# Attention phase: two-stage Q/K ring, row maxima computed two query blocks ahead, max rows copied by the Scalar engine

A Trainium2 kernel in raw Bass, reviewed for correctness before it was run.

## The reference

~~~python
import numpy as np
import jax
import jax.numpy as jnp
def _softmax(x, axis=-1):
    return jax.nn.softmax(x, axis=axis)
def _gelu(x):
    return jax.nn.gelu(x, approximate=True)
def _silu(x):
    return jax.nn.silu(x)
def _sigmoid(x):
    return jax.nn.sigmoid(x)
def _layernorm(x, axis=-1, eps=1e-05):
    m = jnp.mean(x, axis=axis, keepdims=True)
    v = jnp.var(x, axis=axis, keepdims=True)
    return (x - m) / jnp.sqrt(v + eps)
def _scatter_add(tgt, idx, src, axis=0):
    return tgt.at[idx].add(src)
def _segment_sum(src, seg, n):
    return jax.ops.segment_sum(src, seg, n)
kernel_name = 'mk_prb_d1_jaxref_r4_5b9f2b'
def setup_inputs(seed: int=0):
    np.random.seed(seed)
    _w = jnp.asarray
    def _L0_attn_setup():
        import jax, jax.numpy as jnp
        import numpy as np
        HIDDEN = 256
        HEADS = 16
        HEAD_DIM = HIDDEN // HEADS
        SCALE = HEAD_DIM ** (-0.5)
        key = jax.random.key(seed)
        ks = jax.random.split(key, 9)
        init = 1.0 / np.sqrt(HIDDEN)
        hidden_states = jax.random.normal(ks[0], (8, 256, HIDDEN), dtype=jnp.float32)
        def lin(k):
            kw, kb = jax.random.split(k)
            W = jax.random.uniform(kw, (HIDDEN, HIDDEN), jnp.float32, -init, init)
            b = jax.random.uniform(kb, (HIDDEN,), jnp.float32, -init, init)
            return (W, b)
        Wq, bq = lin(ks[1])
        Wk, bk = lin(ks[2])
        Wv, bv = lin(ks[3])
        Wo, bo = lin(ks[4])
        return {'hidden_states': hidden_states, 'Wq': Wq, 'bq': bq, 'Wk': Wk, 'bk': bk, 'Wv': Wv, 'bv': bv, 'Wo': Wo, 'bo': bo}
    _L0_attn_in = _L0_attn_setup()
    def _L0_ffn_setup():
        import jax, jax.numpy as jnp
        import numpy as np
        import math
        GOLDEN_CENTER = 1.0 / math.e
        GOLDEN_LOWER = 0.5 - math.log(4.0 / 3.0)
        GOLDEN_UPPER = 0.5
        B, T, D = (4, 512, 256)
        E = 8
        I = 1024 // (E // 2)
        def _routing_weights(x, Wr, temperature):
            inh = jax.nn.sigmoid(x @ Wr / temperature)
            in_zone = (inh >= GOLDEN_LOWER) & (inh <= GOLDEN_UPPER)
            dist = jnp.abs(inh - GOLDEN_CENTER)
            w = jnp.exp(-dist / 0.1) * in_zone.astype(x.dtype)
            wsum = w.sum(axis=-1, keepdims=True)
            no_expert = wsum < 1e-08
            fb = jnp.exp(-dist / 0.3)
            _, top2 = jax.lax.top_k(fb, 2)
            fb_mask = jax.nn.one_hot(top2, E, dtype=x.dtype).sum(axis=-2)
            fb_w = fb * fb_mask
            fb_w = fb_w / jnp.clip(fb_w.sum(axis=-1, keepdims=True), 1e-08)
            w = jnp.where(no_expert, fb_w, w)
            wsum = w.sum(axis=-1, keepdims=True)
            return w / jnp.clip(wsum, 1e-08)
        key = jax.random.key(seed)
        k = jax.random.split(key, 6)
        s_d = 1.0 / math.sqrt(D)
        s_i = 1.0 / math.sqrt(I)
        return {'x': jax.random.normal(k[0], (B, T, D), jnp.float32), 'Wg': jax.random.normal(k[1], (E, D, I), jnp.float32) * s_d, 'Wu': jax.random.normal(k[2], (E, D, I), jnp.float32) * s_d, 'Wd': jax.random.normal(k[3], (E, I, D), jnp.float32) * s_i, 'Wr': jax.random.normal(k[4], (D, E), jnp.float32) * s_d, 'temperature': jnp.ones((1,), jnp.float32)}
    _L0_ffn_in = _L0_ffn_setup()
    _d = {'L0_attn_hidden_states': _L0_attn_in['hidden_states'], 'L0_attn_Wq': _L0_attn_in['Wq'], 'L0_attn_bq': _L0_attn_in['bq'], 'L0_attn_Wk': _L0_attn_in['Wk'], 'L0_attn_bk': _L0_attn_in['bk'], 'L0_attn_Wv': _L0_attn_in['Wv'], 'L0_attn_bv': _L0_attn_in['bv'], 'L0_attn_Wo': _L0_attn_in['Wo'], 'L0_attn_bo': _L0_attn_in['bo'], 'L0_ffn_Wg': _L0_ffn_in['Wg'], 'L0_ffn_Wu': _L0_ffn_in['Wu'], 'L0_ffn_Wd': _L0_ffn_in['Wd'], 'L0_ffn_Wr': _L0_ffn_in['Wr'], 'L0_ffn_temperature': _L0_ffn_in['temperature']}
    _x0 = _d['L0_attn_hidden_states']
    _d['L0_attn_hidden_states'] = jax.random.normal(jax.random.fold_in(jax.random.key(seed), 1), (2, 4096, 256), dtype=_x0.dtype)
    del _x0
    return _d
def reference(L0_attn_hidden_states, L0_attn_Wq, L0_attn_bq, L0_attn_Wk, L0_attn_bk, L0_attn_Wv, L0_attn_bv, L0_attn_Wo, L0_attn_bo, L0_ffn_Wg, L0_ffn_Wu, L0_ffn_Wd, L0_ffn_Wr, L0_ffn_temperature):
    def _L0_attn_ref(hidden_states, Wq, bq, Wk, bk, Wv, bv, Wo, bo):
        import jax, jax.numpy as jnp
        import numpy as np
        HIDDEN = 256
        HEADS = 16
        HEAD_DIM = HIDDEN // HEADS
        SCALE = HEAD_DIM ** (-0.5)
        b, s, d = hidden_states.shape
        q = (hidden_states @ Wq.T + bq).reshape(b, s, HEADS, HEAD_DIM)
        k = (hidden_states @ Wk.T + bk).reshape(b, s, HEADS, HEAD_DIM)
        v = (hidden_states @ Wv.T + bv).reshape(b, s, HEADS, HEAD_DIM)
        q = q * SCALE
        scores = jnp.einsum('bqhd,bkhd->bhqk', q, k)
        probs = jax.nn.softmax(scores.astype(jnp.float32), axis=-1).astype(scores.dtype)
        out = jnp.einsum('bhqk,bkhd->bqhd', probs, v).reshape(b, s, d)
        return out @ Wo.T + bo
    def _L0_ffn_ref(x, Wg, Wu, Wd, Wr, temperature):
        import jax, jax.numpy as jnp
        import numpy as np
        import math
        GOLDEN_CENTER = 1.0 / math.e
        GOLDEN_LOWER = 0.5 - math.log(4.0 / 3.0)
        GOLDEN_UPPER = 0.5
        B, T, D = (4, 512, 256)
        E = 8
        I = 1024 // (E // 2)
        def _routing_weights(x, Wr, temperature):
            inh = jax.nn.sigmoid(x @ Wr / temperature)
            in_zone = (inh >= GOLDEN_LOWER) & (inh <= GOLDEN_UPPER)
            dist = jnp.abs(inh - GOLDEN_CENTER)
            w = jnp.exp(-dist / 0.1) * in_zone.astype(x.dtype)
            wsum = w.sum(axis=-1, keepdims=True)
            no_expert = wsum < 1e-08
            fb = jnp.exp(-dist / 0.3)
            _, top2 = jax.lax.top_k(fb, 2)
            fb_mask = jax.nn.one_hot(top2, E, dtype=x.dtype).sum(axis=-2)
            fb_w = fb * fb_mask
            fb_w = fb_w / jnp.clip(fb_w.sum(axis=-1, keepdims=True), 1e-08)
            w = jnp.where(no_expert, fb_w, w)
            wsum = w.sum(axis=-1, keepdims=True)
            return w / jnp.clip(wsum, 1e-08)
        weights = _routing_weights(x, Wr, temperature)
        gate = jnp.einsum('btd,edi->beti', x, Wg)
        up = jnp.einsum('btd,edi->beti', x, Wu)
        h = jax.nn.silu(gate) * up
        e_out = jnp.einsum('beti,eid->betd', h, Wd)
        out = jnp.einsum('bte,betd->btd', weights, e_out)
        return out
    x = L0_attn_hidden_states
    xn = _layernorm(x, axis=-1)
    x = x + _L0_attn_ref(xn, L0_attn_Wq, L0_attn_bq, L0_attn_Wk, L0_attn_bk, L0_attn_Wv, L0_attn_bv, L0_attn_Wo, L0_attn_bo) + _L0_ffn_ref(xn, L0_ffn_Wg, L0_ffn_Wu, L0_ffn_Wd, L0_ffn_Wr, L0_ffn_temperature)
    return x
_drawn_inputs = setup_inputs
def setup_inputs(seed=0):
    import zlib
    import numpy as np
    out = dict(_drawn_inputs(seed))
    spreads = {}
    factors = {'L0_attn_Wq': 8.0,
     'L0_attn_bq': 8.0,
     'L0_attn_Wk': 8.0,
     'L0_attn_bk': 64.0,
     'L0_attn_Wv': 6.714,
     'L0_attn_bv': 2.761,
     'L0_attn_bo': 3.59}
    for name, (base, spread) in spreads.items():
        noise = np.random.default_rng([zlib.crc32(name.encode()), seed]).standard_normal(out[name].shape)
        drawn = base * np.exp(spread * noise) if base else spread * noise
        out[name] = jnp.asarray(drawn.astype(out[name].dtype))
    for name, factor in factors.items():
        out[name] = (out[name] * factor).astype(out[name].dtype)
    return out
~~~

## The kernel before

This version passed the check below.

Parts that the change does not touch are left out, as marked.

~~~python
import concourse.bass as bass
from concourse import mybir
from contextlib import ExitStack
F32 = mybir.dt.float32
BF16 = mybir.dt.bfloat16
F32R = mybir.dt.float32r
ALU = mybir.AluOpType
ACT = mybir.ActivationFunctionType
AX = mybir.AxisListType
P = 128
B, S, D = 2, 4096, 256
H, HD = 16, 16
E, FI = 8, 256
TOK = B * S
KC = D // P
GT = 512
NG = TOK // GT
TPG = GT // P
NT = TOK // P
HEADS = B * H
QB = S // GT
KB = S // P
QUAD = 4
QUADS = KB // QUAD
MAXW = 1024
MAXU = S // MAXW
UNITS = TPG * MAXU
PAIRS = ((0, 0), (0, 1), (1, 0), (1, 1), (0, 2), (2, 0))
ROWS = len(PAIRS) * HD
ROWSM = ROWS + 2
VC = 32
PRING = 2 * QUAD
SCALE = HD ** -0.5
EPS = 1e-5
CENTER, LOWER, UPPER = 0.36787944117144233, 0.5 - 0.28768207245178085, 0.5
TINY = 1e-8
DMA = 16
def tools(nc, ctx):
    def sb(name, shape, dt):
        return ctx.enter_context(nc.sbuf_tensor(name, shape, dt))
    def pb(name, shape, dt):
        return ctx.enter_context(nc.psum_tensor(name, shape, dt))
    def sem(name):
        return ctx.enter_context(nc.semaphore(name))
    return sb, pb, sem
def wait_alone(engine, sem, value, passed):
    engine.wait_ge(sem, value)
    engine.sem_inc(passed, 1)
def product(nc, out, lhs, rhs, low_low=False):
    terms = [(a, b) for k in range(len(lhs)) for a, b in ((0, 0), (0, 1), (1, 0)) + (((1, 1),) if low_low else ())]
    terms = [(k, a, b) for k in range(len(lhs)) for a, b in terms[:len(terms) // len(lhs)]]
# ... lines 52 to 54 left out
def setup_phase(nc, a, c):
    with ExitStack() as ctx:
# ... lines 57 to 73 left out
        experts = ("Wg", "Wu", "Wd")
        def load_experts(engine, n):
            engine.dma_start(raw[n][:, :, :, :], a[experts[n]].rearrange("e (c p) i -> p e c i", p=P)).then_inc(s_raw[n], DMA)
        @block.sync
        def _(sp):
            for n, name in enumerate(("Wq", "Wk", "Wv", "Wo")):
                sp.dma_start(wnat[:, n, :, :], a[name].rearrange("(c p) i -> p c i", p=P)).then_inc(s_w, DMA)
            sp.dma_start(bq[:, :], a["bq"].rearrange("(c p) -> p c", p=P), allow_slow_non_contiguous=True).then_inc(s_small, DMA)
            sp.dma_start(c.bk[:, :], a["bk"].rearrange("(c p) -> p c", p=P), allow_slow_non_contiguous=True).then_inc(s_small, DMA)
            sp.dma_start(c.bv[:, :], a["bv"].partition_broadcast(P)).then_inc(s_small, DMA)
            sp.dma_start(c.bo[:, :], a["bo"].partition_broadcast(P)).then_inc(s_small, DMA)
# ... lines 85 to 109 left out
        @block.scalar
        def _(act):
            for n in range(3):
                load_experts(act, n)
            for u in range(3 * KC):
                act.wait_ge(s_t, u + 1)
                nc.scalar.activation(c.wT[u // KC][0][:, u % KC, :], psT[u % 2][:, 0:D], ACT.Identity).then_inc(s_high, 1)
            for n in range(3):
                act.wait_ge(s_raw[n], DMA)
                for e0 in (0, E // 2):
                    nc.scalar.activation(c.experts[0][:, n, e0:e0 + E // 2, :, :], raw[n][:, e0:e0 + E // 2, :, :], ACT.Identity).then_inc(s_ehigh, 1)
        @block.vector
        def _(dve):
# ... lines 123 to 146 left out
MISC = (("x", 0, "dve"), ("x", 1, "dve"), ("route", 0, "dve"), ("q", 0, "act"), ("q", 1, "act"),
        ("k", 0, "act"), ("k", 1, "act"), ("v", 0, "dve"), ("v", 1, "dve"))
MISC_AFTER = {1: (0, 1), 2: (2,), 3: (3, 4), 5: (5, 6), 7: (7, 8)}
MISC_ACT = sum(m[2] == "act" for m in MISC)
MISC_DVE = len(MISC) - MISC_ACT
SPLITS = 2 * KC
LINKS = 25
def emptied(n):
    return sum(m[2] == MISC[n][2] for m in MISC[:n + 1])
def token_phase(nc, a, c):
    with ExitStack() as ctx:
# ... lines 158 to 165 left out
        gated = [sb(f"gated{i}", [P, GT], F32) for i in range(2)]
        hraw = [sb(f"hraw{i}", [P, GT], F32) for i in range(2)]
        hid = [[sb(f"hid{i}{hl}", [P, KC, GT], F32R) for hl in range(2)] for i in range(2)]
        v_sb = [sb(f"v_sb{i}", [P, 2, D], F32) for i in range(2)]
        stats = sb("stats", [P, TPG, 6], F32)
# ... lines 171 to 177 left out
        misc = [pb(f"misc{i}", [P, 512], F32) for i in range(2)]
        gate = [pb(f"gate{i}", [P, GT], F32) for i in range(2)]
        up = [pb(f"up{i}", [P, GT], F32) for i in range(2)]
        down = [pb(f"down{i}", [P, 2, D], F32) for i in range(2)]
        x_loaded = [sem(f"x_loaded{i}") for i in range(2)]
# ... lines 183 to 205 left out
        vchain = sem("vector_chain")
        passed = sem("passed")
        block = ctx.enter_context(nc.Block())
        def rolled(engine, before, body):
            before()
            with engine.Fori(0, NG // 2 - 1) as gg:
                body(2 * gg, 0, False, True)
                body(2 * gg + 1, 1, False, True)
            body(NG - 2, 0, False, False)
            body(NG - 1, 1, True, False)
        def tokens_of(dram, g):
            return dram[bass.ds(g * GT, GT), :].rearrange("(t p) d -> p t d", p=P)
        @block.sync
        def _(sp):
            def load(g, par):
                sp.dma_start(x_in[par][:, :, :], tokens_of(a["x"], g)).then_inc(x_loaded[par], DMA)
            def store_parts(g):
                for u in range(SPLITS):
                    w, half = divmod(u, KC)
                    wait_alone(sp, parts_ready, g * SPLITS + u + 1 + 2, passed)
                    sp.dma_start(c.parts_d[w, :, half * P:(half + 1) * P, bass.ds(g * GT, GT)].rearrange("r p t -> p r t"),
                                 part[u % 2][:, :, :]).then_inc(parts_stored[u % 2], DMA)
            def store_v(g):
                for i in range(2):
                    wait_alone(sp, misc_dve, g * MISC_DVE + emptied(len(MISC) - 2 + i), passed)
                    sp.dma_start(c.v_d[bass.ds(g * GT + 2 * i * P, 2 * P), :].rearrange("(t p) d -> p t d", p=P),
                                 v_sb[i][:, :, :]).then_inc(v_stored[i], DMA)
            def before():
                for i in range(2):
                    sp.sem_inc(base_stored[i], DMA)
                    sp.sem_inc(parts_stored[i], DMA)
                    sp.sem_inc(v_stored[i], DMA)
                load(0, 0)
                load(1, 1)
                store_parts(0)
                store_v(0)
            def body(g, par, last, more):
                if more:
                    sp.wait_ge(xn_done, g + 1)
                    wait_alone(sp, base_init, g + 1, passed)
                    load(g + 2, par)
                if not last:
                    store_parts(g + 1)
                    store_v(g + 1)
                wait_alone(sp, down_used, (g + 1) * E * 2 + 2, passed)
                sp.dma_start(tokens_of(c.base_d, g), base[par][:, :, :]).then_inc(base_stored[par], DMA)
            rolled(sp, before, body)
            for i in range(2):
                sp.wait_ge(base_stored[i], (NG // 2 + 1) * DMA)
                sp.wait_ge(parts_stored[i], (SPLITS // 2 * NG + 1) * DMA)
                sp.wait_ge(v_stored[i], (NG + 1) * DMA)
        def pieces(pair, c0=0, cols=None):
            return [[v[:, k, c0:c0 + cols if cols else None] for v in pair] for k in range(KC)]
        def tile_of(pair, t):
            return pieces(pair, t * P, P)
        @block.tensor
        def _(pe):
            def misc_unit(g, par, n, first):
                kind, i, _ = MISC[n]
                if n >= 2:
                    prev = n - 2
                    pe.wait_ge(misc_act if MISC[prev][2] == "act" else misc_dve,
                               g * (MISC_ACT if MISC[prev][2] == "act" else MISC_DVE) + emptied(prev))
                elif not first:
                    pe.wait_ge(misc_dve, (g - 1) * MISC_DVE + emptied(len(MISC) - 2 + n))
                bank = misc[(par * len(MISC) + n) % 2]
# ... lines 272 to 275 left out
                elif kind == "route":
                    pe.wait_ge(misc_dve, g * MISC_DVE + KC)
                    for t in range(TPG):
                        last = product(nc, bank[:, t * E:(t + 1) * E], tile_of(xT[par], t), pieces(c.wr), low_low=True)
                elif kind in "qk":
                    last = product(nc, bank[:, :], pieces(c.wT["qk".index(kind)], i * P, P), pieces(xT[par]))
                else:
                    for j in range(2):
                        last = product(nc, bank[:, j * D:(j + 1) * D], tile_of(xT[par], 2 * i + j), pieces(c.wT[2]))
# ... lines 285 to 302 left out
            def before():
                for n in range(len(MISC)):
                    misc_unit(0, 0, n, True)
            def body(g, par, last, more):
                for e in range(E):
                    gate_up(g, par, e)
                    if e:
                        down_proj(g, e - 1)
                    if not last:
                        for n in MISC_AFTER.get(e, ()):
                            misc_unit(g + 1, 1 - par, n, False)
                down_proj(g, E - 1)
            rolled(pe, before, body)
        @block.scalar
        def _(act):
            def root(g):
                act.wait_ge(stats_done, g + 1)
                nc.scalar.activation(std[:, :], mv[:, :, 1], ACT.Sqrt, bias=c.eps[:, 0:1]).then_inc(std_done, 1)
            def misc_unit(g, par, n):
                kind, i, _ = MISC[n]
                if kind == "route":
                    act.wait_ge(misc_dve, g * MISC_DVE + emptied(n))
                    nc.scalar.activation(rt[:, 1, :, :], rt[:, 0, :, :], ACT.Exp, scale=-1.0).then_inc(exp_given, 1)
                    act.wait_ge(dist_ready, g + 1)
                    nc.scalar.activation(rt[:, 6, :, :], rt[:, 5, :, :], ACT.Exp, scale=-1.0 / 0.1).then_inc(exp_given, 1)
                    nc.scalar.activation(rt[:, 7, :, :], rt[:, 5, :, :], ACT.Exp, scale=-1.0 / 0.3).then_inc(exp_given, 1)
                    return
                if kind == "v":
                    return
                act.wait_ge(misc_full, g * len(MISC) + n + 1)
                bank = misc[(par * len(MISC) + n) % 2]
                if kind == "x":
                    nc.scalar.activation(xT[par][0][:, i, :], bank[:, :], ACT.Identity).then_inc(xh_ready, 1)
                    return
                u = (0 if kind == "q" else KC) + i
                bias, scale = (c.bqs, SCALE) if kind == "q" else (c.bk, 1.0)
                act.wait_ge(rest_ready, g * SPLITS + u + 1)
                nc.scalar.activation(full[u % 2][:, :], bank[:, :], ACT.Identity, bias=bias[:, i:i + 1], scale=scale)
                act.wait_ge(parts_stored[u % 2], (g * (SPLITS // 2) + u // 2 + 1) * DMA)
                nc.scalar.activation(part[u % 2][:, 0, :], bank[:, :], ACT.Identity, bias=bias[:, i:i + 1],
                                     scale=scale).then_inc(misc_act, 1)
            def before():
# ... lines 345 to 347 left out
            def body(g, par, last, more):
                for e in range(E):
                    for half in range(KC):
                        act.wait_ge(gu_full, (g * E + e) * KC + half + 1)
                        nc.scalar.activation(gated[half][:, :], gate[half][:, :], ACT.Silu).then_inc(silu_done, 1)
                    for half in range(KC):
                        act.wait_ge(hid_ready, (g * E + e) * KC + half + 1 + 2)
                        nc.scalar.activation(hid[e % 2][0][:, half, :], hraw[half][:, :], ACT.Identity).then_inc(hh_ready, 1)
                    if not last:
                        if e == 0:
                            root(g + 1)
                        for n in MISC_AFTER.get(e, ()):
                            misc_unit(g + 1, 1 - par, n)
            rolled(act, before, body)
        @block.gpsimd
        def _(pool):
# ... lines 364 to 369 left out
            def misc_unit(g, n):
                kind, i, _ = MISC[n]
                if kind in ("q", "k"):
                    u = (0 if kind == "q" else KC) + i
                    wait_alone(pool, rest_ready, g * SPLITS + u + 1 + 2, passed)
                    nc.gpsimd.tensor_copy(part[u % 2][:, 1, :], rest[u % 2][:, :]).then_inc(second_ready, 1)
                    pool.wait_ge(second_ready, g * SPLITS + u + 1)
# ... lines 377 to 384 left out
            def body(g, par, last, more):
                for e in range(E):
                    for half in range(KC):
                        pool.wait_ge(hh_ready, (g * E + e) * KC + half + 1)
                        nc.gpsimd.tensor_tensor(hid[e % 2][1][:, half, :], hraw[half][:, :], hid[e % 2][0][:, half, :],
                                                ALU.subtract).then_inc(hl_ready, 1)
                    if not last:
                        if e == 0:
                            base_start(g + 1, 1 - par)
# ... lines 394 to 397 left out
        def _(dve):
# ... lines 399 to 401 left out
            def norm(g, par, first):
# ... lines 403 to 405 left out
                ins.then_inc(vchain, 1)
                wait_alone(dve, vchain, g * LINKS + 1, passed)
                for t in range(TPG):
                    ins = nc.vector.bn_aggr(mv[:, t, :], stats[:, t, :])
                ins.then_inc(stats_done, 1)
                dve.wait_ge(std_done, g + 1)
                step(nc.vector.reciprocal(rstd[:, :], std[:, :]), vchain, g * LINKS + 2)
                if not first:
                    dve.wait_ge(misc_dve, (g - 1) * MISC_DVE + KC)
                for t in range(TPG):
# ... lines 416 to 465 left out
            def misc_unit(g, par, n):
# ... lines 467 to 476 left out
                elif kind in ("q", "k"):
                    u = (0 if kind == "q" else KC) + i
                    dve.wait_ge(misc_act, g * MISC_ACT + emptied(n))
                    dve.wait_ge(parts_ready, g * SPLITS + u + 1)
# ... lines 481 to 500 left out
            def before():
                dve.sem_inc(rest_ready, 2)
                dve.sem_inc(hid_ready, 2)
                dve.sem_inc(down_used, 2)
                norm(0, 0, True)
                for n in range(len(MISC)):
                    misc_unit(0, 0, n)
            def body(g, par, last, more):
                for e in range(E):
                    for half in range(KC):
                        dve.wait_ge(silu_done, (g * E + e) * KC + half + 1)
                        dve.wait_ge(hl_ready, (g * E + e) * KC + half + 1)
                        nc.vector.tensor_tensor(hraw[half][:, :], gated[half][:, :], up[half][:, :], ALU.mult).then_inc(hid_ready, 1)
                    if e:
                        add_expert(g, par, e - 1)
                    if not last:
                        if e == 0:
                            norm(g + 1, 1 - par, False)
                        for n in MISC_AFTER.get(e, ()):
                            misc_unit(g + 1, 1 - par, n)
                add_expert(g, par, E - 1)
            rolled(dve, before, body)
def attention_phase(nc, a, c):
    with ExitStack() as ctx:
        sb, pb, sem = tools(nc, ctx)
        RING = 3
        kr = sb("kr", [P, RING * S], BF16)
        qr = sb("qr", [P, RING * S], BF16)
        pr = sb("pr", [P, PRING, GT], F32)
        v_all = sb("v_all", [P, NT, D], F32)
        vst = [sb(f"vst{i}", [P, KB - QUAD, VC], F32) for i in range(2)]
        vtail = sb("vtail", [P, QUAD, VC], F32)
        oT = sb("oT", [P, GT], F32)
        mx = sb("mx", [P, TPG, MAXU], F32)
        nm = sb("nm", [P, TPG], F32)
        nmp = sb("nmp", [P, TPG, 2], BF16)
        osum = sb("osum", [P, TPG, HD + 1], F32)
        rden = sb("rden", [P, TPG], F32)
        sc = [pb(f"sc{i}", [P, MAXW], F32) for i in range(2)]
        st = [pb(f"st{i}", [P, GT], F32) for i in range(2)]
        pv = pb("pv", [P, GT], F32)
        post = pb("post", [P, GT], F32)
        loaded = [sem(f"loaded{i}") for i in range(2)]
        v_loaded = sem("v_loaded")
        v_cols = sem("v_columns_set")
        ones_set = sem("ones_set")
        sc_full = sem("sc_full")
        sc_read = sem("sc_read")
        nmp_ready = sem("nmp_ready")
        mt_full = sem("mt_full")
        m_rows = sem("m_rows")
        st_full = sem("st_full")
        exp_done = sem("exp_done")
        pv_done = sem("pv_done")
        pv_read = sem("pv_read")
        o_full = sem("o_full")
        o_read = sem("o_read")
        v_ready = sem("v_ready")
        vt_ready = sem("vt_ready")
        passed = sem("passed_a")
        max_chain, out_chain = sem("max_chain"), sem("out_chain")
        LOADS = 2 * len(PAIRS)
        block = ctx.enter_context(nc.Block())
        def rolled(engine, slot):
            slot(0, 0, 0, False, False, True)
            with engine.Fori(1, QB) as qb:
                slot(0, qb, 0, True, True, True)
            with engine.Fori(0, HEADS // 2 - 1) as i:
                with engine.Fori(0, QB) as qb:
                    slot(2 * i + 1, qb, 1, True, True, True)
                with engine.Fori(0, QB) as qb:
                    slot(2 * i + 2, qb, 0, True, True, True)
            slot(HEADS - 1, 0, 1, True, True, False)
            with engine.Fori(1, QB) as qb:
                slot(HEADS - 1, qb, 1, True, False, False)
        def ring(stage):
            return (stage % RING) * S
        @block.sync
        def _(sp):
            def load(n, par):
                h, tok = n % H, (n // H) * S
                for w, dst in ((0, qr), (1, kr)):
                    for i, pair in enumerate(PAIRS):
                        sp.dma_start(dst[i * HD:(i + 1) * HD, bass.ds(ring(n), S)],
                                     c.parts_d[w, pair[w], bass.ds(h * HD, HD), bass.ds(tok, S)]).then_inc(loaded[par], DMA)
            def reload(n, par):
                wait_alone(sp, st_full, (n - RING + 1) * QB * KB, passed)
                load(n, par)
            load(0, 0)
            sp.dma_start(v_all[:, :, :], c.v_d.rearrange("(t p) d -> p t d", p=P)).then_inc(v_loaded, DMA)
            load(1, 1)
            sp.wait_ge(loaded[0], LOADS * DMA)
            load(2, 0)
            with sp.Fori(0, (HEADS - RING - 1) // 2) as i:
                reload(2 * i + RING, 1)
                reload(2 * i + RING + 1, 0)
            reload(HEADS - 1, 1)
        @block.gpsimd
        def _(pool):
            def v_of(n, k0, k1):
                return v_all[:, bass.ds((n // H) * KB + k0, k1 - k0), bass.ds((n % H) * HD, HD)]
            def tail(n):
                nc.gpsimd.tensor_copy(vtail[:, :, 0:HD], v_of(n, KB - QUAD, KB)).then_inc(vt_ready, 1)
            def main(n, par):
                nc.gpsimd.tensor_copy(vst[par][:, :, 0:HD], v_of(n, 0, KB - QUAD)).then_inc(v_ready, 1)
            for v in (vst[0], vst[1], vtail):
                nc.gpsimd.memset(v[:, :, HD:HD + 1], 1.0).then_inc(v_cols, 1)
                nc.gpsimd.memset(v[:, :, HD + 1:VC], 0.0).then_inc(v_cols, 1)
            pool.wait_ge(v_loaded, DMA)
            main(0, 0)
            tail(0)
            main(1, 1)
            def stage(n, par):
                wait_alone(pool, pv_done, n * QB * QUADS + 2, passed)
                tail(n)
                main(n + 1, 1 - par)
            with pool.Fori(0, HEADS // 2 - 1) as i:
                stage(2 * i + 1, 1)
                stage(2 * i + 2, 0)
            pool.wait_ge(pv_done, (HEADS - 1) * QB * QUADS + 2)
            tail(HEADS - 1)
        @block.tensor
        def _(pe):
            def max_unit(stage, qb, u):
                t, k = divmod(u, MAXU)
                n = (stage * QB + qb) * UNITS + u
                pe.wait_ge(sc_read, n + 1)
                for j in range(MAXW // GT):
                    last = nc.tensor.matmul(sc[u % 2][:, j * GT:(j + 1) * GT],
                                            qr[0:ROWS, bass.ds(ring(stage) + qb * GT + t * P, P)],
                                            kr[0:ROWS, bass.ds(ring(stage) + k * MAXW + j * GT, GT)], start=True, stop=True)
                last.then_inc(sc_full, 1)
            def max_rows(n):
                pe.wait_ge(nmp_ready, n + 1)
                for t in range(TPG):
                    last = nc.tensor.matmul(post[ROWS:ROWSM, t * P:(t + 1) * P], nmp[:, t, :], c.identb[:, :], start=True, stop=True)
                last.then_inc(mt_full, 1)
            def scores(stage, qb, kb):
                n = (stage * QB + qb) * KB + kb
                pe.wait_ge(exp_done, n + 1)
                nc.tensor.matmul(st[kb % 2][:, :], kr[0:ROWSM, bass.ds(ring(stage) + kb * P, P)],
                                 qr[0:ROWSM, bass.ds(ring(stage) + qb * GT, GT)], start=True, stop=True).then_inc(st_full, 1)
            def times_v(quad, v, exps):
                pe.wait_ge(exp_done, exps + 2)
                for j in range(QUAD):
                    last = nc.tensor.matmul(pv[VC * j:VC * (j + 1), :], v[:, j, :], pr[:, (quad % 2) * QUAD + j, :],
                                            start=(quad == 0), stop=(quad == QUADS - 1))
                last.then_inc(pv_done, 1)
            def out_back(s):
                pe.wait_ge(pv_read, s + 1)
                for t in range(TPG):
                    last = nc.tensor.transpose(post[:, t * P:(t + 1) * P], oT[:, t * P:(t + 1) * P], c.ident[:, :])
                last.then_inc(o_full, 1)
            pe.sem_inc(pv_done, 2)
            pe.wait_ge(v_cols, 6)
            pe.wait_ge(ones_set, 1)
            pe.wait_ge(loaded[0], LOADS * DMA)
            with pe.Fori(0, QB) as qb:
                for u in range(UNITS):
                    max_unit(0, qb, u)
                max_rows(qb)
            def slot(stage, qb, par, pending_out, pending_max, maxima):
                s = stage * QB + qb
                pe.wait_ge(m_rows, s + 1)
                if maxima:
                    pe.wait_ge(loaded[1 - par], ((stage + 1) // 2 + 1) * LOADS * DMA)
                for quad in range(QUADS):
                    scores(stage, qb, 4 * quad)
                    scores(stage, qb, 4 * quad + 1)
                    if maxima:
                        max_unit(stage + 1, qb, 2 * quad)
                        max_unit(stage + 1, qb, 2 * quad + 1)
                    scores(stage, qb, 4 * quad + 2)
                    scores(stage, qb, 4 * quad + 3)
                    if quad == 0 and pending_out:
                        pe.wait_ge(vt_ready, (s - 1) // QB + 1)
                        times_v(QUADS - 1, vtail, s * KB)
                    if quad == 1:
                        pe.wait_ge(v_ready, stage + 1)
                        if pending_out:
                            pe.wait_ge(pv_read, s)
                    if quad:
                        times_v(quad - 1, vst[par][:, (quad - 1) * QUAD:quad * QUAD, :], s * KB + quad * QUAD)
                    if quad == 2 and pending_out:
                        if pending_max:
                            pe.wait_ge(m_rows, s + QB - 1)
                        else:
                            pe.wait_ge(m_rows, HEADS * QB)
                            pe.wait_ge(o_read, s - 1)
                        out_back(s - 1)
                    if quad == 4 and pending_max:
                        pe.wait_ge(o_read, s)
                        max_rows(s + QB - 1)
            rolled(pe, slot)
            pe.wait_ge(vt_ready, HEADS)
            times_v(QUADS - 1, vtail, HEADS * QB * KB)
            pe.wait_ge(o_read, HEADS * QB - 1)
            out_back(HEADS * QB - 1)
        @block.scalar
        def _(act):
            act.sem_inc(exp_done, 2)
            def sums_read(s):
                act.wait_ge(pv_done, (s + 1) * QUADS + 2)
                nc.scalar.activation(oT[:, :], pv[:, :], ACT.Identity).then_inc(pv_read, 1)
            def slot(stage, qb, par, pending_out, pending_max, maxima):
                s = stage * QB + qb
                for kb in range(KB):
                    if kb % QUAD == 0:
                        act.wait_ge(pv_done, s * QUADS + kb // QUAD + 1)
                    act.wait_ge(st_full, s * KB + kb + 1)
                    nc.scalar.activation(pr[:, kb % PRING, :], st[kb % 2][:, :], ACT.Exp).then_inc(exp_done, 1)
                    if kb == QUAD and pending_out:
                        sums_read(s - 1)
            rolled(act, slot)
            sums_read(HEADS * QB - 1)
        @block.vector
        def _(dve):
            dve.sem_inc(sc_read, 2)
            dve.sem_inc(out_chain, 1)
            nc.vector.memset(kr[ROWS:ROWSM, :], 1.0).then_inc(ones_set, 1)
            def step(instruction, s, value):
                instruction.then_inc(s, 1)
                dve.wait_ge(s, value)
            def max_unit(n, u):
                dve.wait_ge(sc_full, n * UNITS + u + 1)
                nc.vector.reduce_max(mx[:, u // MAXU, u % MAXU:u % MAXU + 1], sc[u % 2][:, :], AX.X).then_inc(sc_read, 1)
            def maxima_done(n):
                dve.wait_ge(sc_read, (n + 1) * UNITS + 2)
                step(nc.vector.tensor_reduce(nm[:, :], mx[:, :, :], AX.X, ALU.max, negate=True), max_chain, 2 * n + 1)
                step(nc.vector.tensor_copy(nmp[:, :, 0], nm[:, :]), max_chain, 2 * n + 2)
                nc.vector.tensor_tensor(nmp[:, :, 1], nm[:, :], nmp[:, :, 0], ALU.subtract).then_inc(nmp_ready, 1)
            def rows_kept(n):
                dve.wait_ge(mt_full, n + 1)
                nc.vector.tensor_copy(qr[ROWS:ROWSM, bass.ds(ring(n // QB) + (n % QB) * GT, GT)],
                                      post[ROWS:ROWSM, :]).then_inc(m_rows, 1)
            def output_kept(s):
                stage, qb = s // QB, s % QB
                dve.wait_ge(out_chain, 2 * s + 1)
                dve.wait_ge(o_full, s + 1)
                o = post[:, :].rearrange("p (t j v) -> p t v j", t=TPG, v=VC)[:, :, 0:HD + 1, :]
                step(nc.vector.tensor_reduce(osum[:, :, :], o, AX.X, ALU.add), o_read, s + 1)
                step(nc.vector.reciprocal(rden[:, :], osum[:, :, HD]), out_chain, 2 * s + 2)
                nc.vector.tensor_tensor(c.attn[:, bass.ds((stage // H) * KB + qb * TPG, TPG), bass.ds((stage % H) * HD, HD)],
                                        osum[:, :, 0:HD], rden[:, :].unsqueeze(2).broadcast_to([P, TPG, HD]),
                                        ALU.mult).then_inc(out_chain, 1)
            with dve.Fori(0, QB) as qb:
                for u in range(UNITS):
                    max_unit(qb, u)
                maxima_done(qb)
                rows_kept(qb)
            def slot(stage, qb, par, pending_out, pending_max, maxima):
                s = stage * QB + qb
                for quad in range(QUADS):
                    if maxima:
                        max_unit(s + QB, 2 * quad)
                        max_unit(s + QB, 2 * quad + 1)
                    if quad == 2 and pending_out:
                        output_kept(s - 1)
                    if quad == 4 and pending_max:
                        rows_kept(s + QB - 1)
                if maxima:
                    maxima_done(s + QB)
            rolled(dve, slot)
            output_kept(HEADS * QB - 1)
def output_phase(nc, a, c):
    with ExitStack() as ctx:
        sb, pb, sem = tools(nc, ctx)
        base = [sb(f"o_base{i}", [P, TPG, D], F32) for i in range(2)]
        att = [sb(f"att{i}", [P, TPG, D], F32) for i in range(2)]
        attT = [sb(f"attT{i}", [P, KC, GT], F32) for i in range(2)]
        tp = [[pb(f"tp{i}{k}", [P, GT], F32) for k in range(KC)] for i in range(2)]
        ob = [[pb(f"ob{i}{k}", [P, 2, D], F32) for k in range(2)] for i in range(2)]
        passed = sem("passed_o")
        base_in = [sem(f"base_in{i}") for i in range(2)]
        stored = [sem(f"stored{i}") for i in range(2)]
        att_ready = sem("att_ready")
        tp_full = sem("tp_full")
        attT_ready = sem("attT_ready")
        ob_full = sem("ob_full")
        sum_ready = sem("sum_ready")
        block = ctx.enter_context(nc.Block())
        def tokens_of(dram, g):
            return dram[bass.ds(g * GT, GT), :].rearrange("(t p) d -> p t d", p=P)
        def rolled(engine, body):
            with engine.Fori(0, NG // 2 - 1) as gg:
                body(2 * gg, 0, True)
                body(2 * gg + 1, 1, True)
            body(NG - 2, 0, True)
            body(NG - 1, 1, False)
        @block.sync
        def _(sp):
            def load(g, par):
                wait_alone(sp, stored[par], (g // 2 + 1) * DMA, passed)
                sp.dma_start(base[par][:, :, :], tokens_of(c.base_d, g)).then_inc(base_in[par], DMA)
            def body(g, par, more):
                if more:
                    load(g + 1, 1 - par)
                wait_alone(sp, sum_ready, g + 1 + 2, passed)
                sp.dma_start(tokens_of(a["out"], g), base[par][:, :, :]).then_inc(stored[par], DMA)
            sp.sem_inc(stored[0], DMA)
            sp.sem_inc(stored[1], DMA)
            load(0, 0)
            rolled(sp, body)
            for i in range(2):
                sp.wait_ge(stored[i], (NG // 2 + 1) * DMA)
        @block.gpsimd
        def _(pool):
            def body(g, par, more):
                wait_alone(pool, attT_ready, g * KC + 2, passed)
                nc.gpsimd.tensor_copy(att[par][:, :, :], c.attn[:, bass.ds(g * TPG, TPG), :]).then_inc(att_ready, 1)
            rolled(pool, body)
        @block.tensor
# ... lines 813 to 832 left out
        @block.scalar
        def _(act):
            def body(g, par, more):
                for k in range(KC):
                    act.wait_ge(tp_full, g * KC + k + 1)
                    if k == 0:
                        act.wait_ge(sum_ready, g + 1)
                    nc.scalar.activation(attT[par][:, k, :], tp[par][k][:, :], ACT.Identity).then_inc(attT_ready, 1)
            act.sem_inc(attT_ready, 4)
            rolled(act, body)
        @block.vector
        def _(dve):
# ... lines 845 to 854 left out
def layer(nc, x, Wq, bq, Wk, bk, Wv, bv, Wo, bo, Wg, Wu, Wd, Wr, temperature, out):
# ... lines 856 to 858 left out
    c.parts_d = nc.dram_tensor("parts_d", (2, 3, D, TOK), BF16, kind="Internal").ap()
    c.base_d = nc.dram_tensor("base_d", (TOK, D), F32, kind="Internal").ap()
    c.v_d = nc.dram_tensor("v_d", (TOK, D), F32, kind="Internal").ap()
    with ExitStack() as ctx:
# ... lines 863 to 865 left out
        c.woT = sb("woT", [P, KC, D], F32)
        with ExitStack() as early_ctx:
            sb, _, _ = tools(nc, early_ctx)
            c.experts = [sb(f"experts{hl}", [P, 3, E, KC, FI], F32R) for hl in range(2)]
# ... lines 870 to 877 left out
        c.attn = ctx.enter_context(nc.sbuf_tensor("attn", [P, NT, D], F32))
        attention_phase(nc, a, c)
        output_phase(nc, a, c)
_INS = ["L0_attn_hidden_states", "L0_attn_Wq", "L0_attn_bq", "L0_attn_Wk", "L0_attn_bk", "L0_attn_Wv", "L0_attn_bv", "L0_attn_Wo",
        "L0_attn_bo", "L0_ffn_Wg", "L0_ffn_Wu", "L0_ffn_Wd", "L0_ffn_Wr", "L0_ffn_temperature"]
def kernel(**inputs):
    import numpy as _np
    import concourse.bacc as _bacc
    from concourse.bass_utils import run_bass_kernel_spmd as _run
    nc = _bacc.Bacc("TRN2", target_bir_lowering=False, num_devices=1)
    arrays, args = {}, []
    for name in _INS:
        arr = _np.ascontiguousarray(inputs[name])
        arrays[f"in_{name}"] = arr
        args.append(nc.dram_tensor(f"in_{name}", arr.shape, mybir.dt.from_np(arr.dtype), kind="ExternalInput").ap())
    args.append(nc.dram_tensor("out_0", (B, S, D), F32, kind="ExternalOutput").ap())
# ... lines 894 to 896 left out
~~~

## The change

The attention phase kept three heads of Q and K on chip because row maxima were computed a whole head ahead of the scores. The new version computes them only `LEAD = 2` query blocks ahead, so a ring of two heads is enough and one `loaded` semaphore replaces the pair. The transposed negative maxima for block `s + 1` are formed in slot `s`, and the copy into `qr[ROWS:ROWSM]` moves from the Vector engine to the Scalar engine. The running sums are also read one key block earlier, and several waits on the shared `post` bank become unnecessary.

~~~diff
--- before.py
+++ after.py
@@ -522,9 +522,9 @@
             rolled(dve, before, body)
 def attention_phase(nc, a, c):
     with ExitStack() as ctx:
         sb, pb, sem = tools(nc, ctx)
-        RING = 3
+        RING = 2
         kr = sb("kr", [P, RING * S], BF16)
         qr = sb("qr", [P, RING * S], BF16)
         pr = sb("pr", [P, PRING, GT], F32)
         v_all = sb("v_all", [P, NT, D], F32)
@@ -539,9 +539,9 @@
         sc = [pb(f"sc{i}", [P, MAXW], F32) for i in range(2)]
         st = [pb(f"st{i}", [P, GT], F32) for i in range(2)]
         pv = pb("pv", [P, GT], F32)
         post = pb("post", [P, GT], F32)
-        loaded = [sem(f"loaded{i}") for i in range(2)]
+        loaded = sem("loaded")
         v_loaded = sem("v_loaded")
         v_cols = sem("v_columns_set")
         ones_set = sem("ones_set")
         sc_full = sem("sc_full")
@@ -559,43 +559,41 @@
         vt_ready = sem("vt_ready")
         passed = sem("passed_a")
         max_chain, out_chain = sem("max_chain"), sem("out_chain")
         LOADS = 2 * len(PAIRS)
+        LEAD = 2
         block = ctx.enter_context(nc.Block())
         def rolled(engine, slot):
-            slot(0, 0, 0, False, False, True)
+            slot(0, 0, 0, False, True, True)
             with engine.Fori(1, QB) as qb:
                 slot(0, qb, 0, True, True, True)
             with engine.Fori(0, HEADS // 2 - 1) as i:
                 with engine.Fori(0, QB) as qb:
                     slot(2 * i + 1, qb, 1, True, True, True)
                 with engine.Fori(0, QB) as qb:
                     slot(2 * i + 2, qb, 0, True, True, True)
-            slot(HEADS - 1, 0, 1, True, True, False)
-            with engine.Fori(1, QB) as qb:
-                slot(HEADS - 1, qb, 1, True, False, False)
+            with engine.Fori(0, QB - LEAD) as qb:
+                slot(HEADS - 1, qb, 1, True, True, True)
+            slot(HEADS - 1, QB - 2, 1, True, True, False)
+            slot(HEADS - 1, QB - 1, 1, True, False, False)
         def ring(stage):
             return (stage % RING) * S
         @block.sync
         def _(sp):
-            def load(n, par):
+            def load(n):
                 h, tok = n % H, (n // H) * S
                 for w, dst in ((0, qr), (1, kr)):
                     for i, pair in enumerate(PAIRS):
                         sp.dma_start(dst[i * HD:(i + 1) * HD, bass.ds(ring(n), S)],
-                                     c.parts_d[w, pair[w], bass.ds(h * HD, HD), bass.ds(tok, S)]).then_inc(loaded[par], DMA)
-            def reload(n, par):
+                                     c.parts_d[w, pair[w], bass.ds(h * HD, HD), bass.ds(tok, S)]).then_inc(loaded, DMA)
+            load(0)
+            sp.dma_start(v_all[:, :, :], c.v_d.rearrange("(t p) d -> p t d", p=P)).then_inc(v_loaded, DMA)
+            sp.wait_ge(loaded, LOADS * DMA)
+            load(1)
+            with sp.Fori(RING, HEADS) as n:
+                wait_alone(sp, loaded, n * LOADS * DMA, passed)
                 wait_alone(sp, st_full, (n - RING + 1) * QB * KB, passed)
-                load(n, par)
-            load(0, 0)
-            sp.dma_start(v_all[:, :, :], c.v_d.rearrange("(t p) d -> p t d", p=P)).then_inc(v_loaded, DMA)
-            load(1, 1)
-            sp.wait_ge(loaded[0], LOADS * DMA)
-            load(2, 0)
-            with sp.Fori(0, (HEADS - RING - 1) // 2) as i:
-                reload(2 * i + RING, 1)
-                reload(2 * i + RING + 1, 0)
-            reload(HEADS - 1, 1)
+                load(n)
         @block.gpsimd
         def _(pool):
             def v_of(n, k0, k1):
                 return v_all[:, bass.ds((n // H) * KB + k0, k1 - k0), bass.ds((n % H) * HD, HD)]
@@ -620,12 +618,12 @@
             pool.wait_ge(pv_done, (HEADS - 1) * QB * QUADS + 2)
             tail(HEADS - 1)
         @block.tensor
         def _(pe):
-            def max_unit(stage, qb, u):
+            def max_unit(n, u):
                 t, k = divmod(u, MAXU)
-                n = (stage * QB + qb) * UNITS + u
-                pe.wait_ge(sc_read, n + 1)
+                stage, qb = n // QB, n % QB
+                pe.wait_ge(sc_read, n * UNITS + u + 1)
                 for j in range(MAXW // GT):
                     last = nc.tensor.matmul(sc[u % 2][:, j * GT:(j + 1) * GT],
                                             qr[0:ROWS, bass.ds(ring(stage) + qb * GT + t * P, P)],
                                             kr[0:ROWS, bass.ds(ring(stage) + k * MAXW + j * GT, GT)], start=True, stop=True)
@@ -653,24 +651,24 @@
                 last.then_inc(o_full, 1)
             pe.sem_inc(pv_done, 2)
             pe.wait_ge(v_cols, 6)
             pe.wait_ge(ones_set, 1)
-            pe.wait_ge(loaded[0], LOADS * DMA)
-            with pe.Fori(0, QB) as qb:
+            pe.wait_ge(loaded, LOADS * DMA)
+            for n in range(LEAD):
                 for u in range(UNITS):
-                    max_unit(0, qb, u)
-                max_rows(qb)
+                    max_unit(n, u)
+            max_rows(0)
             def slot(stage, qb, par, pending_out, pending_max, maxima):
                 s = stage * QB + qb
                 pe.wait_ge(m_rows, s + 1)
                 if maxima:
-                    pe.wait_ge(loaded[1 - par], ((stage + 1) // 2 + 1) * LOADS * DMA)
+                    pe.wait_ge(loaded, ((s + LEAD) // QB + 1) * LOADS * DMA)
                 for quad in range(QUADS):
                     scores(stage, qb, 4 * quad)
                     scores(stage, qb, 4 * quad + 1)
                     if maxima:
-                        max_unit(stage + 1, qb, 2 * quad)
-                        max_unit(stage + 1, qb, 2 * quad + 1)
+                        max_unit(s + LEAD, 2 * quad)
+                        max_unit(s + LEAD, 2 * quad + 1)
                     scores(stage, qb, 4 * quad + 2)
                     scores(stage, qb, 4 * quad + 3)
                     if quad == 0 and pending_out:
                         pe.wait_ge(vt_ready, (s - 1) // QB + 1)
@@ -681,17 +679,13 @@
                             pe.wait_ge(pv_read, s)
                     if quad:
                         times_v(quad - 1, vst[par][:, (quad - 1) * QUAD:quad * QUAD, :], s * KB + quad * QUAD)
                     if quad == 2 and pending_out:
-                        if pending_max:
-                            pe.wait_ge(m_rows, s + QB - 1)
-                        else:
-                            pe.wait_ge(m_rows, HEADS * QB)
-                            pe.wait_ge(o_read, s - 1)
                         out_back(s - 1)
                     if quad == 4 and pending_max:
-                        pe.wait_ge(o_read, s)
-                        max_rows(s + QB - 1)
+                        if pending_out:
+                            pe.wait_ge(o_read, s)
+                        max_rows(s + 1)
             rolled(pe, slot)
             pe.wait_ge(vt_ready, HEADS)
             times_v(QUADS - 1, vtail, HEADS * QB * KB)
             pe.wait_ge(o_read, HEADS * QB - 1)
@@ -701,17 +695,24 @@
             act.sem_inc(exp_done, 2)
             def sums_read(s):
                 act.wait_ge(pv_done, (s + 1) * QUADS + 2)
                 nc.scalar.activation(oT[:, :], pv[:, :], ACT.Identity).then_inc(pv_read, 1)
+            def rows_kept(n):
+                act.wait_ge(mt_full, n + 1)
+                nc.scalar.activation(qr[ROWS:ROWSM, bass.ds(ring(n // QB) + (n % QB) * GT, GT)],
+                                     post[ROWS:ROWSM, :], ACT.Identity).then_inc(m_rows, 1)
+            rows_kept(0)
             def slot(stage, qb, par, pending_out, pending_max, maxima):
                 s = stage * QB + qb
                 for kb in range(KB):
                     if kb % QUAD == 0:
                         act.wait_ge(pv_done, s * QUADS + kb // QUAD + 1)
                     act.wait_ge(st_full, s * KB + kb + 1)
                     nc.scalar.activation(pr[:, kb % PRING, :], st[kb % 2][:, :], ACT.Exp).then_inc(exp_done, 1)
-                    if kb == QUAD and pending_out:
+                    if kb == QUAD - 1 and pending_out:
                         sums_read(s - 1)
+                    if kb == 6 * QUAD - 1 and pending_max:
+                        rows_kept(s + 1)
             rolled(act, slot)
             sums_read(HEADS * QB - 1)
         @block.vector
         def _(dve):
@@ -726,14 +727,12 @@
                 nc.vector.reduce_max(mx[:, u // MAXU, u % MAXU:u % MAXU + 1], sc[u % 2][:, :], AX.X).then_inc(sc_read, 1)
             def maxima_done(n):
                 dve.wait_ge(sc_read, (n + 1) * UNITS + 2)
                 step(nc.vector.tensor_reduce(nm[:, :], mx[:, :, :], AX.X, ALU.max, negate=True), max_chain, 2 * n + 1)
+                if not isinstance(n, int) or n:
+                    dve.wait_ge(mt_full, n)
                 step(nc.vector.tensor_copy(nmp[:, :, 0], nm[:, :]), max_chain, 2 * n + 2)
                 nc.vector.tensor_tensor(nmp[:, :, 1], nm[:, :], nmp[:, :, 0], ALU.subtract).then_inc(nmp_ready, 1)
-            def rows_kept(n):
-                dve.wait_ge(mt_full, n + 1)
-                nc.vector.tensor_copy(qr[ROWS:ROWSM, bass.ds(ring(n // QB) + (n % QB) * GT, GT)],
-                                      post[ROWS:ROWSM, :]).then_inc(m_rows, 1)
             def output_kept(s):
                 stage, qb = s // QB, s % QB
                 dve.wait_ge(out_chain, 2 * s + 1)
                 dve.wait_ge(o_full, s + 1)
@@ -742,25 +741,22 @@
                 step(nc.vector.reciprocal(rden[:, :], osum[:, :, HD]), out_chain, 2 * s + 2)
                 nc.vector.tensor_tensor(c.attn[:, bass.ds((stage // H) * KB + qb * TPG, TPG), bass.ds((stage % H) * HD, HD)],
                                         osum[:, :, 0:HD], rden[:, :].unsqueeze(2).broadcast_to([P, TPG, HD]),
                                         ALU.mult).then_inc(out_chain, 1)
-            with dve.Fori(0, QB) as qb:
-                for u in range(UNITS):
-                    max_unit(qb, u)
-                maxima_done(qb)
-                rows_kept(qb)
+            def maxima_of(n, units):
+                for u in units:
+                    max_unit(n, u)
+                if units[-1] == UNITS - 1:
+                    maxima_done(n)
+            for n in range(LEAD):
+                maxima_of(n, range(UNITS))
             def slot(stage, qb, par, pending_out, pending_max, maxima):
                 s = stage * QB + qb
                 for quad in range(QUADS):
                     if maxima:
-                        max_unit(s + QB, 2 * quad)
-                        max_unit(s + QB, 2 * quad + 1)
+                        maxima_of(s + LEAD, (2 * quad, 2 * quad + 1))
                     if quad == 2 and pending_out:
                         output_kept(s - 1)
-                    if quad == 4 and pending_max:
-                        rows_kept(s + QB - 1)
-                if maxima:
-                    maxima_done(s + QB)
             rolled(dve, slot)
             output_kept(HEADS * QB - 1)
 def output_phase(nc, a, c):
     with ExitStack() as ctx:
~~~

## The check

The check is the build for the chip, then a run in the instruction-level simulator with its race detector on. The run must end, and the outputs must be finite and agree with the reference within bounds. The ways it can end:

A. it passes
B. a data race: two accesses to the same memory (SBUF, PSUM or DRAM) that nothing orders, a PSUM bank conflict among them
C. a semaphore race: a wait that different increments can meet, or an increment or clear that is not ordered with a wait and can change what the wait sees
D. deadlock or hang: instructions wait on each other for ever, whether the build finds the cycle, the simulator stops, or the run times out
E. NaN or inf turns up in an output or on the way
F. wrong values: finite, but they differ from the reference by more than the check allows
G. a read of memory that was never written or still holds another tile's data, or an access out of bounds
H. the build refuses the kernel: no space, an operand or instruction that the hardware rules do not allow, or a check of the builder such as low-precision accumulation
I. the chip stops the program with an error

## The review, before the run

Constants: QB = 8, KB = 32, QUADS = 8, UNITS = 16, HEADS = 32. There are 256 slots, s = 0..255.

**`post` bank (riskiest, since waits were removed).** PE writes it in `out_back(s - 1)` at quad 2 and `max_rows(s + 1)` at quad 4. DVE reads the first and ACT the second.
- Before `out_back(s - 1)`, ACT must have read `max_rows(s)`. `rows_kept(0)` plus one call per slot makes `m_rows` = s + 1 exactly when `rows_kept(s)` is done. Every slot opens with `pe.wait_ge(m_rows, s + 1)`.
- DVE must also have read `out_back(s - 2)`. Slot s - 1 waited `o_read >= s - 1` at quad 4. Slot 254 still has `pending_max`, so slot 255 is covered, and the final `out_back(255)` waits for 255.
- Before `max_rows(s + 1)`, `pe.wait_ge(o_read, s)` covers DVE. Slot 0 skips it and has no earlier `out_back`.
- DVE and ACT reads cannot overlap, because each is separated by a PE write waiting on the other.

**`nmp` and `nm`.** `maxima_done(n)` overwrites `nmp` after `dve.wait_ge(mt_full, n)`, which means `max_rows(n - 1)` has finished.

`nm` is overwritten before that wait, while `tensor_tensor` of n - 1 reads it. The wait `sc_read >= (n + 1) * UNITS + 2` names reductions issued after that `tensor_tensor`. In-order DVE completion therefore orders the two. The kernel that passed already depends on this order: four `bn_aggr` carry one increment on the last. This is the place that deserves the least trust.

`mx` is protected by the `max_chain` step.

**Ring of two.** `load(n)` waits for `st_full >= (n - 1) * 256`, the last score of stage n - 2. That stage's maxima are issued earlier on PE.
- Stage n's maxima start in slot 8n - 2. The load is released at about slot 8(n - 1), so nothing is circular.
- DMA writes partitions 0..95 and ACT writes 96..97.
- The largest column is 4096 + 7·512 + 512 = 8192, the tensor's width.

**`loaded`.** Each load adds 12·16 = 192. `load(1)` waits for 192 and `load(n)` for 192n, so increments of different loads never mix. PE waits for `((s + LEAD) // QB + 1) * 192`: 192 at s = 0, 384 at s = 6, 6144 at s = 253.

**Counts.**
- Maxima: 2 in the prelude plus slots 0..253 give 256.
- `max_rows` and `rows_kept`: 1 plus slots 0..254 give 256.
- The `rolled` split (six looped slots, then QB - 2 and QB - 1) agrees with the flags.

**Deadlock, prelude.** DVE's `maxima_done(1)` needs `mt_full >= 1`. PE gives it after both blocks' units, needing only `nmp_ready >= 1`, which `maxima_done(0)` supplies without waiting for `mt_full`.

**Deadlock, steady state.**
- PE quad 4 needs `nmp_ready >= s + 2`, supplied in slot s - 1.
- DVE quad 7 needs `mt_full >= s + 2`, supplied by PE at quad 4.
- ACT's `rows_kept(s + 1)` follows exp 23, whose score PE issues after `max_rows`.
- `sums_read` after kb = 3 needs the tail `times_v`, issued in quad 0. That needs the previous slot's exps, plus scores 2 and 3, which need exps 0 and 1.

**`pv` and `oT`.** PE restarts `pv` only after `pv_read >= s`. ACT's next `oT` write follows `pv_done` from PE work later than the transposes.

**ACT copy.** Input and output both start at partition 96, two partitions. The values are bf16 numbers passed through an identity matmul, so the Identity result is exact. The Trainium skill's "ScalarE: Activation LUTs" says identity is a filler function in every table set, so Exp remains usable.

**Build.** PSUM still uses 4 + 2 + 1 + 1 = 8 banks and SBUF shrinks. Dynamic `//` and `%` offsets were already used. A register-addressed ACT output is new in the shown attention code; the skill's PSUM page reports measured ACT writes at register-held offsets, so support is plausible.

**Numerics.** The maxima come from the same products, and every score sees the same two max rows.

Chances: A 90, B 4, C 1, D 2, E 0.5, F 0.5, G 0.5, H 1, I 0.5.

Forecast: A.

## The result

The version passed the check.

## An earlier try

An earlier version of this change failed with a data race:

~~~text
RaceCondition: Single-core race (core 0)
WRITE(nmp) without proper synchronization with prior op READ(nmp) which is PE instruction #7633, but this WRITE is only synchronized with PE instructions through #7632.
Prior Instruction I-5356 :  PE Matmult wait:S[nmp_ready]>=1 out=[dt.float32@post_set+49152:[[512, 2], [1, 128]]] in=[dt.bfloat16@identb_set:[[128, 128], [1, 128]], dt.bfloat16@nmp_set:[[8, 128], [1, 2]]] start_tensor_calc=True stop_tensor_calc=True tile_size=(128, 32) tile_position=(0, 96) 
Current Instruction I-8314 : DVE TensorCopy wait:S[max_chain]>=3 out=[dt.bfloat16@nmp_set:[[8, 128], [2, 4]]] in=[dt.float32@nm_set:[[4, 128], [1, 4]]]  update:S[max_chain]++1
~~~

From that version to this one:

~~~diff
--- before.py
+++ after.py
@@ -722,18 +722,20 @@
             def step(instruction, s, value):
                 instruction.then_inc(s, 1)
                 dve.wait_ge(s, value)
             def max_unit(n, u):
                 dve.wait_ge(sc_full, n * UNITS + u + 1)
                 nc.vector.reduce_max(mx[:, u // MAXU, u % MAXU:u % MAXU + 1], sc[u % 2][:, :], AX.X).then_inc(sc_read, 1)
             def maxima_done(n):
                 dve.wait_ge(sc_read, (n + 1) * UNITS + 2)
                 step(nc.vector.tensor_reduce(nm[:, :], mx[:, :, :], AX.X, ALU.max, negate=True), max_chain, 2 * n + 1)
+                if not isinstance(n, int) or n:
+                    dve.wait_ge(mt_full, n)
                 step(nc.vector.tensor_copy(nmp[:, :, 0], nm[:, :]), max_chain, 2 * n + 2)
                 nc.vector.tensor_tensor(nmp[:, :, 1], nm[:, :], nmp[:, :, 0], ALU.subtract).then_inc(nmp_ready, 1)
             def output_kept(s):
                 stage, qb = s // QB, s % QB
                 dve.wait_ge(out_chain, 2 * s + 1)
                 dve.wait_ge(o_full, s + 1)
                 o = post[:, :].rearrange("p (t j v) -> p t v j", t=TPG, v=VC)[:, :, 0:HD + 1, :]
                 step(nc.vector.tensor_reduce(osum[:, :, :], o, AX.X, ALU.add), o_read, s + 1)
                 step(nc.vector.reciprocal(rden[:, :], osum[:, :, HD]), out_chain, 2 * s + 2)
~~~

## Which parts matter

Each of these was run through the same check:

- the change without its part at lines 685 to 714 (from `if pending_max:`) of the kernel before: deadlocked ("DeadlockException: Deadlock detected! / simulate(): machine quiescent with 21 timeline(s) still parked — deadlock: /   core 0 I-5045: parked on SemWait { wait: SyncWait { sync_type: semaphore, id: 151, ant_name: Some("st_full"), wait_mode: sem_ge_reg, wait_value: None, wait_reg: Some("SP_tmp_5042") }, receive_overhead_ns: 0 }")
- the change without its part at lines 730 to 762 (from `step(nc.vector.tensor_copy(nmp[:, :, 0], nm[:, :]), max_chain, 2 * n +`) of the kernel before: deadlocked ("DeadlockException: Deadlock detected! / simulate(): machine quiescent with 41 timeline(s) still parked — deadlock: /   core 0 I-5045: parked on SemWait { wait: SyncWait { sync_type: semaphore, id: 151, ant_name: Some("st_full"), wait_mode: sem_ge_reg, wait_value: None, wait_reg: Some("SP_tmp_5042") }, receive_overhead_ns: 0 }")

## Why

**`nmp` between DVE and PE.** This is the place the earlier try decides. The race report names a DVE `TensorCopy` with `wait:S[max_chain]>=3` and a PE matmul with `wait:S[nmp_ready]>=1`. In `maxima_done(n)` the first value is 2n + 1 with n = 1. In `max_rows(n)` the second is n + 1 with n = 0. So `maxima_done(1)` overwrote `nmp` while `max_rows(0)` could still read it.

The old prelude ran `maxima_done(qb)` and then `rows_kept(qb)` on DVE, and `rows_kept` waits on `mt_full`. That wait served the copy out of `post`, and it also kept DVE from rewriting `nmp` early. Moving `rows_kept` to ACT took it away.

In the new PE prelude the units of blocks 0 and 1 both precede `max_rows(0)`. DVE's `sc_full` waits for block 1 therefore reach only up to the matmul before `max_rows(0)`. That fits "only synchronized with PE instructions through #7632" against #7633. The added `dve.wait_ge(mt_full, n)` restores the order.

From slot 0 on, `max_rows(s + 1)` stands at quad 4. The units of quads 5 to 7, which DVE must reduce before `maxima_done(s + 2)`, come after it on PE. By this reading the wait is needed only at n = 1; a version with the wait only there was not run.

**The move of `rows_kept` must be whole.** Without lines 685 to 714, DVE's `rows_kept` is gone and ACT's is missing, so nothing increments `m_rows`. PE finishes its prelude and stops at the first wait of slot 0, `pe.wait_ge(m_rows, s + 1)`. The printed SP wait on `st_full` lies downstream, because no score is issued.

**DVE and PE preludes must have the same shape.** Without lines 730 to 762, DVE keeps the old prelude.
- DVE order: units of block 0, `maxima_done(0)`, `rows_kept(0)`, then units of block 1.
- PE order: units of block 0, units of block 1, then `max_rows(0)`.
- DVE stops in `rows_kept(0)`, which needs `mt_full >= 1` from `max_rows(0)`.
- `sc_read` is then 2 + 16 = 18. PE's third unit of block 1 needs 16 + 2 + 1 = 19, which only DVE's first reduction of block 1 can give.

Each waits for something the other reaches later. The message as printed shows only the SP wait; this cycle is read from the code.

**`post`.** `m_rows >= s + 1` at slot entry means ACT has copied `max_rows(s)` before `out_back(s - 1)` overwrites the bank. `pe.wait_ge(o_read, s)` means DVE has read that output before `max_rows(s + 1)`. In slots that compute maxima, `sc_read` gives that order too: PE's unit 8 of quad 4 waits for DVE's reduction of unit 6, which DVE issues after `output_kept(s - 1)`. Slot 254 computes no maxima, so dropping the wait there would leave PE free to write beside a DVE read of one bank; not run.

**Ring of two and one `loaded`.** `wait_alone(sp, loaded, n * LOADS * DMA, passed)` lets load n start only when all n earlier loads have landed, so 192 increments per load never mix. `st_full >= (n - 1) * 256` frees the half after the last score of stage n - 2. That stage's maxima precede that score on PE.

**Not settled.** No run leaves out the `o_read` wait, either wait before `load(n)`, or the ring change alone. The two deadlocks show that the halves belong together, not that each line is needed.

## On a chip

The change adds an ACT reader to `post`, so PE, DVE and ACT now share that bank. The Trainium skill's "PSUM — Partial Sum Buffer" says any two of them on one bank and quadrant at once raise an error and can return wrong data. The code orders them by `mt_full`, `m_rows`, `o_full` and `o_read`, but no chip run is shown.

## The review in hindsight

The forecast was right. The deciding steps were tracing `post` through `m_rows` and `o_read`, and the line "`maxima_done(n)` overwrites `nmp` after `dve.wait_ge(mt_full, n)`, which means `max_rows(n - 1)` has finished". The prelude check that `maxima_done(0)` does not wait for `mt_full`, with the steady-state check of PE quad 4 against DVE quad 7, also showed that the new wait makes no cycle.

One real weakness is where trust was placed. The review called the `nm` overwrite the least trusted place, although the kernel that passed already relied on in-order DVE completion elsewhere, for `bn_aggr`. The fragile place was `nmp`, written in the next step: the earlier try raced there at n = 1. The review treated the wait as uniform over n and did not work out that `sc_full` already orders later blocks while the prelude has nothing else. Comparing the PE prelude's order, two blocks of units and then `max_rows(0)`, with DVE's would have shown it.

## What to carry to other kernels

When a copy moves from one engine to another, list every wait that leaves the old engine with it, and ask what else each one protected. Here the `mt_full` wait inside `rows_kept` also guarded `nmp`, and losing it was a race. Check the prelude separately from the steady loop: a different issue order there can remove an ordering that later trips get for free. When the lead of a pipeline changes, write out both engines' preludes side by side, since a half-changed pair deadlocked here.
